# A change to a kernel

A Trainium2 kernel in raw Bass for eight cores. Each change is traced through the code before it is run; then its result is given, and at the end why.

## The inputs

The reference program's inputs, by name, type and shape, before any split over the cores:

~~~text
x: float32 [2, 2048, 512]
ctx_768: float32 [2, 77, 384]
L0_xattn_norm_g: float32 [512]
L0_xattn_norm_b: float32 [512]
L0_xattn_tnorm_g: float32 [384]
L0_xattn_tnorm_b: float32 [384]
L0_xattn_Wq: float32 [512, 512]
L0_xattn_bq: float32 [512]
L0_xattn_Wk: float32 [384, 512]
L0_xattn_bk: float32 [512]
L0_xattn_Wv: float32 [384, 512]
L0_xattn_bv: float32 [512]
L0_ffn_U1: float32 [512, 128]
L0_ffn_V1: float32 [128, 2048]
L0_ffn_b1: float32 [2048]
L0_ffn_U2: float32 [2048, 128]
L0_ffn_V2: float32 [128, 512]
L0_ffn_b2: float32 [512]
~~~

## The kernel

This version passes the check below. Parts that the changes do not touch are left out, as marked.

~~~python
from contextlib import ExitStack
import numpy as np
import concourse.bass as bass
from concourse import mybir
ALU = mybir.AluOpType
ACT = mybir.ActivationFunctionType
AX = mybir.AxisListType
F32 = mybir.dt.float32
F32R = mybir.dt.float32r
P = 128
CORES = 8
EPS = 1e-5
HEADS = 16
DMA = 16
VECS = (("ng", 4), ("nb", 4), ("tg", 3), ("tb", 3), ("bq", 4), ("bk", 4), ("b1", 16))
def xattn_ffn(nc, x, ctx, vecs, rows, Wq, Wk, Wv, U1, V1, U2, V2, out):
    TB, D = x.shape
    N, L = ctx.shape
    F = V1.shape[1]
    RANK = V2.shape[0]
    HD = D // HEADS
    DC, LC, FC, TT = D // P, L // P, F // P, TB // P
    J = P // HD
    G = HEADS // J
    TH = TB // 2
    FP = FC // 2
    SCALE = float(HD) ** -0.5
    RING = 3
    HOLD = 3
    assert TB == 512 and D == 512 and RANK == P and J == 4 and DC == G
    with ExitStack() as stack:
        def sb(name, shape, dt=F32):
            return stack.enter_context(nc.sbuf_tensor(name, shape, dt))
        def sem(name):
            return stack.enter_context(nc.semaphore(name))
# ... lines 36 to 50 left out
        qh = sb("qh", [P, G, TB], F32R)
        ql = sb("ql", [P, G, TB], F32R)
        kf = sb("kf", [P, G, N])
        kbd = sb("kbd", [P, G, J * N], F32R)
# ... lines 55 to 70 left out
        ident = sb("ident", [P, P])
# ... lines 72 to 93 left out
        for name, n in VECS:
            col[name] = vec[:, at:at + n]
            at += n
        quad = stack.enter_context(nc.psum_tensor("quad", [P, J, 512], F32))
        high = [stack.enter_context(nc.psum_tensor(f"bank{i}", [P, 512], F32))[:] for i in range(J, 8)]
        bank = [quad[:, i, :] for i in range(J)] + high
        ctx_bank, key_bank, val_bank, mean_bank = bank[5], bank[4], bank[6], bank[5]
        turn_bank = [bank[0:2], bank[4:6]]
        q_bank = [[bank[6], bank[7], bank[6], bank[7]], [bank[7], bank[6], bank[7], bank[6]]]
        max_bank = [bank[0:4], [bank[4], bank[5], bank[4], bank[5]]]
        turned_max = [bank[0], bank[7]]
        y_bank = [[bank[4], bank[5]], [bank[5], bank[0]]]
        sum_bank = [bank[6], bank[6]]
        yb_bank = [[bank[7], bank[4]], [bank[3], bank[0]]]
        back_bank = [[bank[1], bank[2]], [bank[5], bank[3]]]
        p_bank = [bank[7], bank[0]]
# ... lines 110 to 144 left out
        def half_cols(half):
            return slice(TH * half, TH * (half + 1))
        def tile_cols(t):
            return slice(P * t, P * (t + 1))
        block = stack.enter_context(nc.Block())
# ... lines 150 to 171 left out
            sp.wait_ge(out_done, DMA * TT)
        @block.tensor
        def _(pe):
            def warm_up(n):
                pe.wait_ge(ident_done, 1)
                for _ in range(n):
                    pe.matmul(bank[7][:, 0:P], ident[:], ident[:], start=True, stop=True)
            def turn_context():
                pe.wait_ge(ctx_norm, 1)
                for c in range(LC):
                    mm = pe.transpose(ctx_bank[:, N * c:N * (c + 1)], c_nrm[:, P * c:P * (c + 1)], ident[0:N, 0:N])
                mm.then_inc(ct_full, 1)
            def turn(t):
                half, i = divmod(t, 2)
                pe.wait_ge(norm_done, t + 1)
                if t == 2:
                    pe.wait_ge(ct_done, LC)
                    pe.wait_ge(kf_done, 1)
                for c in range(DC):
                    o = turn_bank[half][c // 2]
                    at = TH * (c % 2) + P * i
                    mm = pe.transpose(o[:, at:at + P], xn[:, t, P * c:P * (c + 1)], ident[:])
                    if c % 2 == 1:
                        mm.then_inc(xt_full, 1)
            def keys(c):
                pe.wait_ge(wk_in[c], DMA)
                pe.wait_ge(ct_done, c + 1)
                for g in range(G):
                    mm = pe.matmul(key_bank[:, N * g:N * (g + 1)], wk[:, c, P * g:P * (g + 1)], c_t[:, c, :],
                                   start=(c == 0 and g == 0), stop=(c == LC - 1 and g == G - 1))
                if c == LC - 1:
                    mm.then_inc(k_full, 1)
            def values(c):
                if c == 0:
                    pe.wait_ge(wv_in, DMA)
                    pe.wait_ge(q_lo, G - 1)
                mm = pe.matmul(val_bank[0:N, :], c_t[:, c, :], wv[:, c, :], start=(c == 0), stop=(c == LC - 1))
                if c == LC - 1:
                    mm.then_inc(v_full, 1)
            def mean_u1():
                pe.wait_ge(u1_sum, 1)
                pe.wait_ge(xth_done, DC)
                pe.wait_ge(xt_dve, 4)
                pe.matmul(mean_bank[:, 0:RANK], inv_d[:].to_broadcast([P, P]), u1_chunks[:], start=True,
                          stop=True).then_inc(mean_full, 1)
            def project_q(half, g):
                o = q_bank[half][g]
                n = G * half + g
# ... lines 220 to 223 left out
                if n >= 2:
                    pe.wait_ge(q_lo, G if n == G else n - 1)
                if half == 0:
                    for i, c in enumerate((0, 2, 1, 3)):
                        if g == 0:
                            pe.wait_ge(xt_dve if c >= 2 else xt_act, i // 2 + 1)
                        mm = pe.matmul(o[:, 0:TH], wq[:, g, P * c:P * (c + 1)], xt[:, c, 0:TH],
                                       start=(i == 0), stop=(i == DC - 1))
# ... lines 232 to 246 left out
            def max_pass(half, g, k):
                t, s = 2 * half + k, 2 * g + k
                pe.wait_ge(q_hi, G * half + g + 1)
                if half == 0 and s == 0:
                    pe.wait_ge(kbd_dve, 2)
                    pe.wait_ge(kbd_act, 2)
                if half == 1 and s == 0:
                    pe.wait_ge(u1_done, 1)
                deep = 4 if half == 0 else 2
                if s >= deep:
                    pe.wait_ge(max_done, 2 * G * half + s + 1 - deep)
                pe.matmul(max_bank[half][s % 4][:, 0:J * N], qh[:, g, tile_cols(t)], kbd[:, g, :],
                          start=True, stop=True).then_inc(max_full, 1)
            def turn_max(half):
                pe.wait_ge(max_done, 2 * G * (half + 1))
                if half == 1:
                    pe.wait_ge(q_lo, 2 * G)
                for k in range(2):
                    mm = pe.transpose(turned_max[half][:, P * k:P * (k + 1)], mneg[:, 2 * half + k, :], ident[:])
                mm.then_inc(mt_full, 1)
            def scores(half, pair):
                if half or pair:
                    pe.wait_ge(exp_done, G * half + 2 * pair)
                if pair == 0:
                    pe.wait_ge(mt_done, half + 1)
                    pe.wait_ge(q_lo, G * half + G)
                if half == 0 and pair == 0:
                    pe.wait_ge(select_done, 1)
# ... lines 275 to 291 left out
                mm.then_inc(sc_full, 1)
            def weights_values(half, g):
                pe.wait_ge(exp_done, G * half + (g + 1 if half == 0 or g < 2 else G))
                if half == 0 and g == 0:
                    pe.wait_ge(v_done, 1)
                    pe.wait_ge(ones_done, G)
                    pe.wait_ge(max_done, 4 * G)
                    pe.wait_ge(q_lo, 2 * G)
                if half == 1 and g == 0:
                    pe.wait_ge(rinv_done, 2)
                at = slice(TH * (g % 2), TH * (g % 2 + 1))
                for j in range(J):
                    hd = J * g + j
                    mm = pe.matmul(y_bank[half][g // 2][HD * j:HD * (j + 1), at], vs[:, HD * hd:HD * (hd + 1)],
                                   w[:, half, hd, :], start=True, stop=True)
                if g % 2:
                    mm.then_inc(y_full, 1)
                for j in range(J):
                    hd = J * g + j
                    mm = pe.matmul(sum_bank[half][HD * j:HD * (j + 1), 0:TH], ones[:, g, :], w[:, half, hd, :],
                                   start=(g == 0), stop=(g == G - 1))
                if g == G - 1:
                    mm.then_inc(sum_full, 1)
            def turn_y(half):
# ... lines 316 to 322 left out
                for k in range(2):
# ... lines 324 to 326 left out
                    mm.then_inc(yb_full, 1)
            def turn_back(t):
                half, k = divmod(t, 2)
                if half == 0:
                    pe.wait_ge(exp_done, 2 * G)
                pe.wait_ge(x1_done, t + 1)
                for c in range(DC):
                    mm = pe.transpose(back_bank[half][k][:, P * c:P * (c + 1)], x1[:, t, P * c:P * (c + 1)], ident[:])
                mm.then_inc(back_full, 1)
# ... lines 336 to 355 left out
            def hidden(half, pair):
                n = FP * half + pair
                if pair == 0:
                    pe.wait_ge(mid_hi, half + 1)
                if n == 0:
                    pe.wait_ge(v1_lo, 4)
                if n >= RING:
                    pe.wait_ge(gelu_done, 2 * (n + 1 - RING))
                for i in range(2):
                    cols = slice(P * (2 * pair + i), P * (2 * pair + i + 1))
                    o = h_bank[n % RING][:, TH * i:TH * (i + 1)]
                    pe.matmul(o, v1s[:, 0, cols], mid[:, 0, half_cols(half)], start=True, stop=False)
                    pe.matmul(o, v1s[:, 1, cols], mid[:, 0, half_cols(half)], start=False, stop=False)
                    if pair == 0:
                        pe.wait_ge(mid_done, half + 1)
                    mm = pe.matmul(o, v1s[:, 0, cols], mid[:, 1, half_cols(half)], start=False, stop=True)
                mm.then_inc(h_full, 1)
            def down2_hi(half, pair):
                n = FP * half + pair
                if half == 0:
                    pe.wait_ge(h_hi_act, pair + 1)
                else:
                    pe.wait_ge(h_hi_dve, pair + 1)
                if n == 0:
                    pe.wait_ge(u2_lo, 4)
                o = u2_bank[half][:, 0:TH]
                for i in range(2):
                    f = 2 * pair + i
                    for part in range(2):
                        pe.matmul(o, u2s[:, part, f, :], hs[0][:, n % HOLD, TH * i:TH * (i + 1)],
                                  start=(f == 0 and part == 0), stop=False)
            def down2_lo(half, pair):
                n = FP * half + pair
                o = u2_bank[half][:, 0:TH]
                pe.wait_ge(h_lo, n + 1)
                for i in range(2):
                    f = 2 * pair + i
                    mm = pe.matmul(o, u2s[:, 0, f, :], hs[1][:, n % HOLD, TH * i:TH * (i + 1)],
                                   start=False, stop=(f == FC - 1))
                mm.then_inc(h_used, 1)
            def up2(t):
# ... lines 397 to 400 left out
                pe.matmul(out_bank[t][:], mid2[:, 0, tile_cols(t)], v2s[:, 0, :], start=True, stop=False)
                pe.matmul(out_bank[t][:], mid2[:, 0, tile_cols(t)], v2s[:, 1, :], start=False, stop=False)
                pe.wait_ge(mid2_done, t + 1)
                pe.matmul(out_bank[t][:], mid2[:, 1, tile_cols(t)], v2s[:, 0, :], start=False, stop=True).then_inc(out_full, 1)
            warm_up(10)
            warm_up(1)
            turn_context()
            warm_up(1)
            warm_up(1)
            warm_up(1)
            warm_up(1)
            warm_up(1)
            keys(0)
            warm_up(1)
            keys(1)
            turn(0)
            turn(1)
            keys(2)
            project_q(0, 0)
            warm_up(1)
            project_q(0, 1)
            max_pass(0, 0, 0)
            project_q(0, 2)
            max_pass(0, 0, 1)
            turn(2)
            max_pass(0, 1, 0)
            max_pass(0, 1, 1)
            max_pass(0, 2, 0)
            turn(3)
            values(0)
            project_q(0, 3)
            max_pass(0, 2, 1)
            values(1)
            values(2)
            max_pass(0, 3, 0)
            mean_u1()
            max_pass(0, 3, 1)
            project_q(1, 0)
            project_q(1, 1)
            max_pass(1, 0, 0)
            turn_max(0)
            max_pass(1, 0, 1)
            project_q(1, 2)
            max_pass(1, 1, 0)
            scores(0, 0)
            max_pass(1, 1, 1)
            max_pass(1, 2, 0)
            project_q(1, 3)
            max_pass(1, 2, 1)
            max_pass(1, 3, 0)
            max_pass(1, 3, 1)
            scores(0, 1)
            turn_max(1)
            weights_values(0, 0)
            weights_values(0, 1)
            scores(1, 0)
            weights_values(0, 2)
            weights_values(0, 3)
            scores(1, 1)
            turn_y(0)
# ... lines 461 to 466 left out
            down1(0)
            spread_rstd(0)
            turn_y(1)
            hidden(0, 0)
            hidden(0, 1)
            hidden(0, 2)
            turn_back(2)
            hidden(0, 3)
            turn_back(3)
            hidden(0, 4)
            down2_hi(0, 0)
            down2_lo(0, 0)
            down2_hi(0, 1)
            hidden(0, 5)
            down2_lo(0, 1)
            down2_hi(0, 2)
            down2_lo(0, 2)
            down2_hi(0, 3)
            hidden(0, 6)
            down2_lo(0, 3)
            hidden(0, 7)
            down1(1)
            spread_rstd(1)
            down2_hi(0, 4)
            down2_lo(0, 4)
            down2_hi(0, 5)
            down2_lo(0, 5)
            down2_hi(0, 6)
            hidden(1, 0)
            hidden(1, 1)
            down2_lo(0, 6)
            hidden(1, 2)
            down2_hi(0, 7)
            hidden(1, 3)
            hidden(1, 4)
            down2_hi(1, 0)
            down2_lo(0, 7)
            down2_lo(1, 0)
            hidden(1, 5)
            down2_hi(1, 1)
            down2_lo(1, 1)
            hidden(1, 6)
            down2_hi(1, 2)
            down2_lo(1, 2)
            down2_hi(1, 3)
            down2_lo(1, 3)
            hidden(1, 7)
            up2(0)
            down2_hi(1, 4)
            down2_lo(1, 4)
            down2_hi(1, 5)
            down2_lo(1, 5)
            down2_hi(1, 6)
# ... lines 520 to 526 left out
        def _(act):
            def exp_table():
                act.wait_ge(consts, 1)
                act.activation(table[:], mhalf[:, 0:1], ACT.Exp)
            def gelu_table():
                act.activation(table[:], mhalf[:, 0:1], ACT.Gelu_apprx_tanh)
            def context():
                act.wait_ge(vec_in, DMA)
                act.wait_ge(ct_full, 1)
                for c in range(LC):
                    act.activation(c_t[:, c, :], ctx_bank[:, N * c:N * (c + 1)], ACT.Identity, bias=col["tb"][:, c:c + 1],
                                   scale=col["tg"][:, c:c + 1]).then_inc(ct_done, 1)
            def key_block(j):
                act.wait_ge(kh_done, 1)
                act.wait_ge(zeroed, 1)
                act.activation(kbd[HD * j:HD * (j + 1), :, N * j:N * (j + 1)], kh[HD * j:HD * (j + 1), :, :],
                               ACT.Copy).then_inc(kbd_act, 1)
            def turned():
                act.wait_ge(xt_full, 3)
                for c in range(2):
                    act.activation(xt[:, c, half_cols(0)], turn_bank[0][0][:, TH * c:TH * (c + 1)], ACT.Identity,
                                   bias=col["nb"][:, c:c + 1], scale=col["ng"][:, c:c + 1]).then_inc(xt_act, 1)
            def turned_hi(c):
                if c < 2:
                    act.wait_ge(xt_full, 7)
                else:
                    act.wait_ge(xt_dve, 4)
                act.activation(xth[:, c, :], turn_bank[1][c // 2][:, TH * (c % 2):TH * (c % 2 + 1)], ACT.Identity,
                               bias=col["nb"][:, c:c + 1], scale=col["ng"][:, c:c + 1]).then_inc(xth_done, 1)
            def query_weight_hi(g):
                act.wait_ge(wq_in[g], DMA)
                act.activation(wqs[:, 0, g, :], wq[:, g, :], ACT.Copy).then_inc(wq_hi, 1)
            def query(half, g):
                act.wait_ge(q_full, G * half + g + 1)
                act.activation(qh[:, g, half_cols(half)], q_bank[half][g][:, 0:TH], ACT.Identity,
                               bias=col["bq"][:, g:g + 1]).then_inc(q_hi, 1)
            def exponent(half, g):
                act.wait_ge(sc_full, 2 * half + g // 2 + 1)
                act.activation(w[:, half, J * g:J * (g + 1), :], quad[0:N, :, TH * (g % 2):TH * (g % 2 + 1)],
                               ACT.Exp).then_inc(exp_done, 1)
            def lift(half, i):
                act.wait_ge(y_full, 2 * half + i + 1)
                act.activation(yt[:, half, 2 * i:2 * i + 2, :], y_bank[half][i][:].rearrange("p (g t) -> p g t", g=2),
                               ACT.Copy).then_inc(yt_done, 1)
            def turned_back(t):
                half, k = divmod(t, 2)
                act.wait_ge(back_full, t + 1)
                if t == 0:
                    act.wait_ge(q_full, 2 * G)
                if t == 2:
                    act.wait_ge(p_full, 1)
                act.activation(xth[:, :, P * k:P * (k + 1)], back_bank[half][k][:].rearrange("p (c t) -> p c t", c=DC),
                               ACT.Copy).then_inc(x1t_done, 1)
            def down_weight_hi():
                act.wait_ge(u1_done, 1)
                act.activation(u1s[:, 0], u1[:], ACT.Copy).then_inc(u1_hi, 1)
            def copy_p(half):
                act.wait_ge(p_full, half + 1)
                act.activation(p_sb[:, half_cols(half)], p_bank[half][:, 0:TH], ACT.Copy).then_inc(p_copy, 1)
            def weight_hi(part):
                cols = slice(D * part, D * (part + 1))
                act.wait_ge(v1_in, DMA)
                act.activation(v1s[:, 0, cols], v1[:, cols], ACT.Copy).then_inc(v1_hi, 1)
            def weight3_hi():
                act.wait_ge(v2_in, DMA)
                act.activation(v2s[:, 0, :], v2[:], ACT.Copy).then_inc(v2_hi, 1)
            def weight2_hi(part):
                four = slice(4 * part, 4 * (part + 1))
                act.wait_ge(u2_in, DMA)
                act.wait_ge(q_full, G + part + 1)
                act.activation(u2s[:, 0, four, :], u2[:, four, :], ACT.Copy).then_inc(u2_hi, 1)
            def gelu(half, pair):
                n = FP * half + pair
                act.wait_ge(h_full, n + 1)
                if n >= 2:
                    act.wait_ge(h_lo, n - 1)
                for i in range(2):
                    f = 2 * pair + i
                    act.activation(h[:, n % 2, TH * i:TH * (i + 1)], h_bank[n % RING][:, TH * i:TH * (i + 1)],
                                   ACT.Gelu_apprx_tanh, bias=col["b1"][:, f:f + 1]).then_inc(gelu_done, 1)
            def round_h(pair):
                act.wait_ge(gelu_done, 2 * pair + 2)
                if pair >= HOLD:
                    act.wait_ge(h_used, pair + 1 - HOLD)
                act.activation(hs[0][:, pair % HOLD, :], h[:, pair % 2, :], ACT.Copy).then_inc(h_hi_act, 1)
            exp_table()
            context()
            query_weight_hi(0)
            turned()
            key_block(2)
            query(0, 0)
            key_block(3)
            query_weight_hi(1)
            query_weight_hi(2)
            query_weight_hi(3)
            query(0, 1)
            query(0, 2)
            turned_hi(0)
            turned_hi(1)
            turned_hi(2)
            turned_hi(3)
            query(0, 3)
            query(1, 0)
            query(1, 1)
            weight2_hi(0)
            weight2_hi(1)
            query(1, 2)
            weight_hi(0)
            exponent(0, 0)
            exponent(0, 1)
            query(1, 3)
            weight2_hi(2)
            weight_hi(1)
            exponent(0, 2)
            exponent(0, 3)
            lift(0, 0)
            weight3_hi()
            weight_hi(2)
            exponent(1, 0)
            exponent(1, 1)
            weight2_hi(3)
            lift(0, 1)
            exponent(1, 2)
            exponent(1, 3)
            lift(1, 0)
            weight_hi(3)
            down_weight_hi()
            turned_back(0)
            turned_back(1)
            lift(1, 1)
            copy_p(0)
            gelu_table()
            gelu(0, 0)
            round_h(0)
            gelu(0, 1)
            turned_back(2)
            round_h(1)
            gelu(0, 2)
            round_h(2)
            gelu(0, 3)
            round_h(3)
            gelu(0, 4)
            round_h(4)
            turned_back(3)
            gelu(0, 5)
            gelu(0, 6)
            round_h(5)
            copy_p(1)
            round_h(6)
            gelu(0, 7)
            round_h(7)
            gelu(1, 0)
            gelu(1, 1)
            gelu(1, 2)
            gelu(1, 3)
            gelu(1, 4)
            gelu(1, 5)
            gelu(1, 6)
            gelu(1, 7)
        @block.vector
        def _(dve):
            def select_sums():
                dve.wait_ge(ident_done, 1)
                dve.tensor_reduce(select_raw[:], ident[:].rearrange("p (j i) -> p i j", j=J)[:, 0:G, :], AX.X,
                                  ALU.add).then_inc(select_sum, 1)
            def context_stats():
                dve.wait_ge(ctx_in, DMA)
                dve.bn_stats(cst[:], c_raw[:]).then_inc(ctx_step, 1)
            def context_variance():
                dve.wait_ge(ctx_step, 1)
                dve.bn_aggr(cmv[:], cst[:]).then_inc(ctx_step, 1)
# ... lines 698 to 712 left out
            def keys_hi():
                dve.wait_ge(kf_done, 1)
                dve.tensor_copy(kh[:], kf[:]).then_inc(kh_done, 1)
            def key_block(j):
                dve.wait_ge(kh_done, 1)
                dve.wait_ge(zeroed, 1)
                dve.tensor_copy(kbd[HD * j:HD * (j + 1), :, N * j:N * (j + 1)],
                                kh[HD * j:HD * (j + 1), :, :]).then_inc(kbd_dve, 1)
# ... lines 721 to 723 left out
            def u1_centred():
                dve.wait_ge(mean_full, 1)
                dve.tensor_tensor(u1[:], u1[:], mean_bank[:, 0:RANK].unsqueeze(1).to_broadcast([P, DC, RANK]),
                                  ALU.subtract).then_inc(u1_done, 1)
            def values_out():
                dve.wait_ge(v_full, 1)
                dve.wait_ge(rowv_in, DMA)
                dve.tensor_tensor(vs[:], val_bank[0:N, :], row_v[:], ALU.add).then_inc(v_done, 1)
            def stats1(t):
                dve.wait_ge(x_in[t], DMA)
                dve.bn_stats(st1[:, t, :], xs[:, t, :]).then_inc(st1_done, 1)
            def aggregate1(t):
                dve.wait_ge(st1_done, t + 1)
                dve.bn_aggr(mv1[:, t, :], st1[:, t, :]).then_inc(mv1_done, 1)
            def variance1(t):
                dve.wait_ge(mv1_done, t + 1)
                dve.tensor_scalar(var1[:, t:t + 1], mv1[:, t, 1:2], 1.0 + EPS, EPS * EPS, ALU.mult, ALU.add).then_inc(ln1_var, 1)
            def normalise(t):
                dve.wait_ge(ln1_rstd, t + 1)
                dve.tensor_scalar(xn[:, t, :], xs[:, t, :], mv1[:, t, 0:1], rs1[:, t:t + 1], ALU.subtract,
                                  ALU.mult).then_inc(norm_done, 1)
            def turned(half):
                dve.wait_ge(xt_full, 4 * half + 4)
                for c in range(2, DC):
                    dve.tensor_scalar(xt[:, c, half_cols(half)], turn_bank[half][1][:, TH * (c - 2):TH * (c - 1)],
                                      col["ng"][:, c:c + 1], col["nb"][:, c:c + 1], ALU.mult, ALU.add).then_inc(xt_dve, 1)
            def turned_low(c):
                dve.wait_ge(xth_done, 2)
                dve.tensor_scalar(xt[:, c, TH:TB], turn_bank[1][0][:, TH * c:TH * (c + 1)],
                                  col["ng"][:, c:c + 1], col["nb"][:, c:c + 1], ALU.mult, ALU.add).then_inc(xt_dve, 1)
            def tokens_lo():
                dve.wait_ge(xth_done, DC)
                dve.wait_ge(xt_dve, 6)
                dve.tensor_tensor(xtl[:], xt[:, :, TH:TB], xth[:], ALU.subtract).then_inc(xtl_done, 1)
            def query_lo(half, g):
                n = G * half + g
                dve.wait_ge(q_hi, n + 1)
                dve.scalar_tensor_tensor(out=ql[:, g, half_cols(half)], in0=q_bank[half][g][:, 0:TH],
                                         scalar=col["bq"][:, g:g + 1], in1=qh[:, g, half_cols(half)], op0=ALU.add,
                                         op1=ALU.subtract).then_inc(q_lo, 1)
            def reduce_max(half, g, k):
                t, s = 2 * half + k, 2 * g + k
                if s == 0 and half == 0:
                    dve.wait_ge(zeroed, 2)
                dve.wait_ge(max_full, 2 * G * half + s + 1)
                dve.tensor_reduce(mneg[:, t, g:g + HD * (J - 1) + 1:HD],
                                  max_bank[half][s % 4][:, 0:J * N].rearrange("p (j n) -> p j n", j=J), AX.X, ALU.max,
                                  negate=True).then_inc(max_done, 1)
            def turned_max_copy(half):
                dve.wait_ge(mt_full, half + 1)
                dve.tensor_copy(mneg_t[:, half_cols(half)], turned_max[half][:, 0:TH]).then_inc(mt_done, 1)
            def sums_copy(half):
                dve.wait_ge(sum_full, half + 1)
                dve.tensor_copy(sums[:, half, :], sum_bank[half][:, 0:TH]).then_inc(sums_done, 1)
            def invert(half):
                dve.wait_ge(sb_full, half + 1)
                for k in range(2):
                    dve.reciprocal(rinv[:, 2 * half + k, :].rearrange("p (g j) -> p g j", j=J),
                                   sum_bank[half][:, P * k:P * (k + 1)].rearrange("p (j i) -> p i j", j=J)[:, 0:G, :]).then_inc(rinv_done, 1)
            def divide(t):
                half, k = divmod(t, 2)
                dve.wait_ge(rinv_done, t + 1)
                dve.wait_ge(yb_full, t + 1)
                dve.tensor_tensor(y[:, t, :].rearrange("p (h d) -> p h d", d=HD),
                                  yb_bank[half][k][:].rearrange("p (h d) -> p h d", d=HD),
                                  rinv[:, t, :].unsqueeze(2).to_broadcast([P, HEADS, HD]), ALU.mult).then_inc(div_done, 1)
            def residual(t):
                dve.wait_ge(div_done, t + 1)
                dve.tensor_tensor(x1[:, t, :], xs[:, t, :], y[:, t, :], ALU.add).then_inc(x1_done, 1)
            def stats2(t):
                dve.wait_ge(x1_done, t + 1)
                dve.bn_stats(st2[:, t, :], x1[:, t, :]).then_inc(st2_done, 1)
            def aggregate2(t):
                dve.wait_ge(st2_done, t + 1)
                dve.bn_aggr(mv2[:, t, :], st2[:, t, :]).then_inc(mv2_done, 1)
            def back_lo(t):
                half, k = divmod(t, 2)
                dve.wait_ge(x1t_done, t + 1)
                dve.tensor_tensor(xtl[:, :, P * k:P * (k + 1)], back_bank[half][k][:].rearrange("p (c t) -> p c t", c=DC),
                                  xth[:, :, P * k:P * (k + 1)], ALU.subtract).then_inc(x1l_done, 1)
            def variance2(half):
                two = slice(2 * half, 2 * half + 2)
                dve.wait_ge(mv2_done, 2 * half + 2)
                dve.tensor_scalar(var2[:, two], mv2[:, two, 1], EPS, None, ALU.add).then_inc(ln2_var, 1)
            def middle(half):
                cols = half_cols(half)
                dve.wait_ge(p_copy, half + 1)
                dve.wait_ge(rsb_full, half + 1)
                dve.tensor_tensor(mid_f[:, cols], rsb_bank[half][:, 0:TH], p_sb[:, cols], ALU.mult).then_inc(mid_f_done, 1)
            def middle_hi(half):
                cols = half_cols(half)
                dve.wait_ge(mid_f_done, half + 1)
                dve.tensor_copy(mid[:, 0, cols], mid_f[:, cols]).then_inc(mid_hi, 1)
            def middle_lo(half):
                cols = half_cols(half)
                dve.wait_ge(mid_hi, half + 1)
                dve.tensor_tensor(mid[:, 1, cols], mid_f[:, cols], mid[:, 0, cols], ALU.subtract).then_inc(mid_done, 1)
            def split_hi(pair):
                n = FP + pair
                dve.wait_ge(gelu_done, 2 * n + 2)
                dve.wait_ge(h_used, n + 1 - HOLD)
                dve.tensor_copy(hs[0][:, n % HOLD, :], h[:, n % 2, :]).then_inc(h_hi_dve, 1)
            def split(half, pair):
                n = FP * half + pair
                dve.wait_ge(h_hi_dve if half else h_hi_act, pair + 1)
                dve.tensor_tensor(hs[1][:, n % HOLD, :], h[:, n % 2, :], hs[0][:, n % HOLD, :],
                                  ALU.subtract).then_inc(h_lo, 1)
            def middle2(t):
                half = t // 2
                dve.wait_ge(h_used, FP * (half + 1))
                at = P * (t % 2)
                dve.tensor_copy(mid2[:, 0, tile_cols(t)], u2_bank[half][:, at:at + P]).then_inc(mid2_hi, 1)
            def middle2_lo(t):
                at = P * (t % 2)
                dve.wait_ge(mid2_hi, t + 1)
                dve.tensor_tensor(mid2[:, 1, tile_cols(t)], u2_bank[t // 2][:, at:at + P], mid2[:, 0, tile_cols(t)],
                                  ALU.subtract).then_inc(mid2_done, 1)
            def result(t):
                dve.wait_ge(x1b_done, t + 1)
                dve.wait_ge(out_full, t + 1)
                dve.tensor_tensor(xo[:, t, :], out_bank[t][:], x1b[:, t, :], ALU.add).then_inc(out_sum, 1)
            context_stats()
            context_variance()
            context_eps()
            stats1(0)
            context_normalise()
            aggregate1(0)
            stats1(1)
            variance1(0)
            key_bias()
            normalise(0)
            aggregate1(1)
            variance1(1)
            normalise(1)
            turned(0)
            keys_out()
            keys_hi()
            key_block(0)
            stats1(2)
            key_block(1)
            aggregate1(2)
            query_lo(0, 0)
            variance1(2)
            stats1(3)
            aggregate1(3)
            normalise(2)
            variance1(3)
            select_sums()
            query_lo(0, 1)
            reduce_max(0, 0, 0)
            normalise(3)
            query_lo(0, 2)
            reduce_max(0, 0, 1)
            reduce_max(0, 1, 0)
            turned(1)
            u1_sums()
            turned_low(0)
            turned_low(1)
            reduce_max(0, 1, 1)
            reduce_max(0, 2, 0)
            query_lo(0, 3)
            tokens_lo()
            values_out()
            reduce_max(0, 2, 1)
            u1_centred()
            reduce_max(0, 3, 0)
            reduce_max(0, 3, 1)
            query_lo(1, 0)
            reduce_max(1, 0, 0)
            turned_max_copy(0)
            reduce_max(1, 0, 1)
            query_lo(1, 1)
            reduce_max(1, 1, 0)
            query_lo(1, 2)
            reduce_max(1, 1, 1)
            reduce_max(1, 2, 0)
            reduce_max(1, 2, 1)
            query_lo(1, 3)
            reduce_max(1, 3, 0)
            reduce_max(1, 3, 1)
            turned_max_copy(1)
            sums_copy(0)
            invert(0)
            divide(0)
            divide(1)
            residual(0)
            residual(1)
            stats2(0)
            stats2(1)
            aggregate2(0)
            sums_copy(1)
            aggregate2(1)
            variance2(0)
            back_lo(0)
            back_lo(1)
            middle(0)
            middle_hi(0)
            invert(1)
            middle_lo(0)
            divide(2)
            residual(2)
            divide(3)
            residual(3)
            split(0, 0)
            stats2(2)
            aggregate2(2)
            split(0, 1)
            stats2(3)
            aggregate2(3)
            variance2(1)
            split(0, 2)
            split(0, 3)
            split(0, 4)
            split(0, 5)
            back_lo(2)
            back_lo(3)
            middle(1)
            middle_hi(1)
            middle_lo(1)
            split(0, 6)
            split(0, 7)
            split_hi(0)
            split(1, 0)
            split_hi(1)
            split(1, 1)
            middle2(0)
            split_hi(2)
            middle2(1)
            split(1, 2)
            split_hi(3)
            split(1, 3)
            split_hi(4)
            split(1, 4)
            middle2_lo(0)
            split_hi(5)
            split(1, 5)
            split_hi(6)
            split(1, 6)
            split_hi(7)
            middle2_lo(1)
            split(1, 7)
            result(0)
            middle2(2)
            middle2(3)
            middle2_lo(2)
            middle2_lo(3)
# ... lines 970 to 973 left out
        def _(pool):
            def constants():
                pool.memset(mhalf[:], -0.5).then_inc(consts, 1)
                pool.memset(ident[:], 0.0).then_inc(consts, 1)
                pool.memset(inv_d[:], 1.0 / D)
            def identity():
                pool.wait_ge(consts, 2)
                pool.affine_select(out=ident[:], in_=ident[:], compare_op=ALU.not_equal, fill=1.0, base=0,
                                   pattern=[[-1, P]], channel_multiplier=1).then_inc(ident_done, 1)
            def clear_keys():
                pool.memset(kbd[:].bitcast(F32), 0.0).then_inc(zeroed, 1)
            def clear_maxima():
                pool.memset(mneg[:], 0.0).then_inc(zeroed, 1)
# ... lines 987 to 989 left out
            def rstd1(t):
                pool.wait_ge(ln1_var, t + 1)
                pool.tensor_tensor(rs1[:, t:t + 1], var1[:, t:t + 1], mhalf[:, 0:1], ALU.pow).then_inc(ln1_rstd, 1)
            def rstd2(half):
                two = slice(2 * half, 2 * half + 2)
                pool.wait_ge(ln2_var, half + 1)
                pool.tensor_tensor(rs2[:, two], var2[:, two], mhalf[:], ALU.pow).then_inc(ln2_rstd, 1)
            def ones_columns():
                pool.memset(ones[:], 0.0).then_inc(zeroed, 1)
                pool.wait_ge(zeroed, 3)
                for g in range(G):
                    pool.memset(ones[:, g, g:g + 1], 1.0).then_inc(ones_done, 1)
            def selector():
                pool.wait_ge(select_sum, 1)
                pool.tensor_copy(select[:], select_raw[:].unsqueeze(2).to_broadcast([P, G, N])).then_inc(select_done, 1)
            def keys_lo():
                pool.wait_ge(kh_done, 1)
                pool.tensor_tensor(kl[:], kf[:], kh[:], ALU.subtract).then_inc(kl_done, 1)
            def down_weight_lo():
                pool.wait_ge(u1_hi, 1)
                pool.tensor_tensor(u1s[:, 1], u1[:], u1s[:, 0], ALU.subtract).then_inc(u1_lo, 1)
            def query_weight_lo(g):
                pool.wait_ge(wq_hi, g + 1)
                pool.tensor_tensor(wqs[:, 1, g, :], wq[:, g, :], wqs[:, 0, g, :], ALU.subtract).then_inc(wq_lo, 1)
            def weight_lo(part):
                cols = slice(D * part, D * (part + 1))
                pool.wait_ge(v1_hi, part + 1)
                pool.tensor_tensor(v1s[:, 1, cols], v1[:, cols], v1s[:, 0, cols], ALU.subtract).then_inc(v1_lo, 1)
            def weight3_lo():
                pool.wait_ge(v2_hi, 1)
                pool.tensor_tensor(v2s[:, 1, :], v2[:], v2s[:, 0, :], ALU.subtract).then_inc(v2_lo, 1)
            def weight2_lo(part):
                four = slice(4 * part, 4 * (part + 1))
                pool.wait_ge(u2_hi, part + 1)
                pool.tensor_tensor(u2s[:, 1, four, :], u2[:, four, :], u2s[:, 0, four, :], ALU.subtract).then_inc(u2_lo, 1)
            def bias2(t):
                if t == 0:
                    pool.wait_ge(rowo_in, DMA)
                pool.wait_ge(x1_done, t + 1)
                pool.tensor_tensor(x1b[:, t, :], x1[:, t, :], row_o[:], ALU.add).then_inc(x1b_done, 1)
            constants()
            identity()
            context_rstd()
            rstd1(0)
            clear_keys()
            rstd1(1)
            query_weight_lo(0)
            rstd1(2)
            clear_maxima()
            rstd1(3)
            ones_columns()
            query_weight_lo(1)
            keys_lo()
            query_weight_lo(2)
            selector()
            weight2_lo(0)
            query_weight_lo(3)
            weight_lo(0)
            weight2_lo(1)
            down_weight_lo()
            weight3_lo()
            weight2_lo(2)
            weight_lo(1)
            weight_lo(2)
            bias2(0)
            weight2_lo(3)
            weight_lo(3)
            rstd2(0)
            bias2(1)
            rstd2(1)
            bias2(2)
            bias2(3)
def build():
    nc = bass.Bass("TRN2", target_bir_lowering=False, num_devices=CORES)
    shapes = [("x", (512, 512)), ("ctx", (77, 384)), ("vecs", (P, sum(n for _, n in VECS))), ("rows", (1, 1024)),
              ("Wq", (4, P, 512)), ("Wk", (P, 3, 512)), ("Wv", (P, 3, 512)), ("U1", (P, 4, 128)), ("V1", (P, 2048)),
              ("U2", (P, 16, 128)), ("V2", (P, 512))]
    args = [nc.dram_tensor(f"in_{n}", s, F32, kind="ExternalInput").ap() for n, s in shapes]
    args.append(nc.dram_tensor("out", (512, 512), F32, kind="ExternalOutput").ap())
    xattn_ffn(nc, *args)
    return nc
def kernel(**inputs):
# ... lines 1072 to 1075 left out
    B, T, D = x.shape
    per_batch = CORES // B
    TB = T // per_batch
# ... lines 1079 to 1097 left out
~~~

## The check

Each version is built for the chip and then run in the instruction-level simulator with its race detector on. The run must end, and the outputs must be finite and agree with the reference within bounds. A version can fail by a data race, a semaphore race, a deadlock, NaN or inf, wrong values, a read of memory that it has not written, or a refusal by the build. The simulator fills memory that was never written with NaN and refuses most reads of bytes that still belong to an earlier tile. The race detector takes semaphore waits and drains, with what follows from them, as order. Queue order serves between TensorE's matmuls and transposes, except in the row-tile case below; on another engine it does not order a compute instruction's write after an earlier compute instruction's read, whatever the distance. It also counts as data races, when nothing orders them, two engines on one PSUM bank and 32-partition quadrant, reads included; two matmuls from different row tiles of one tiling mode into one bank and quadrant; and two Pool instructions in which different Q7 cores both read or both write the same 16 partitions, the cores being counted from each operand's start partition. A wait on an engine's compute instruction covers its earlier compute instructions. Most reads of SBUF or PSUM bytes last written under another tensor's name are refused, padding included.

## Change 1, to the kernel above

~~~diff
--- before.py
+++ after.py
@@ -97,10 +97,10 @@
         quad = stack.enter_context(nc.psum_tensor("quad", [P, J, 512], F32))
         high = [stack.enter_context(nc.psum_tensor(f"bank{i}", [P, 512], F32))[:] for i in range(J, 8)]
         bank = [quad[:, i, :] for i in range(J)] + high
-        ctx_bank, key_bank, val_bank, mean_bank = bank[5], bank[4], bank[6], bank[5]
+        ctx_bank, key_bank, val_bank, mean_bank = bank[5], bank[4], bank[7], bank[5]
         turn_bank = [bank[0:2], bank[4:6]]
-        q_bank = [[bank[6], bank[7], bank[6], bank[7]], [bank[7], bank[6], bank[7], bank[6]]]
-        max_bank = [bank[0:4], [bank[4], bank[5], bank[4], bank[5]]]
+        q_bank = [[bank[7], bank[6], bank[7], bank[6]], [bank[6], bank[7], bank[6], bank[7]]]
+        max_bank = [2 * bank[0:4], 3 * bank[4:6] + 2 * [bank[5]]]
         turned_max = [bank[0], bank[7]]
         y_bank = [[bank[4], bank[5]], [bank[5], bank[0]]]
         sum_bank = [bank[6], bank[6]]
@@ -175,7 +175,7 @@
             def warm_up(n):
                 pe.wait_ge(ident_done, 1)
                 for _ in range(n):
-                    pe.matmul(bank[7][:, 0:P], ident[:], ident[:], start=True, stop=True)
+                    pe.matmul(bank[2][:, 0:P], ident[:], ident[:], start=True, stop=True)
             def turn_context():
                 pe.wait_ge(ctx_norm, 1)
                 for c in range(LC):
@@ -252,10 +252,10 @@
                     pe.wait_ge(kbd_act, 2)
                 if half == 1 and s == 0:
                     pe.wait_ge(u1_done, 1)
-                deep = 4 if half == 0 else 2
+                deep = 4 if half == 0 else 2 if s < 6 else 1
                 if s >= deep:
                     pe.wait_ge(max_done, 2 * G * half + s + 1 - deep)
-                pe.matmul(max_bank[half][s % 4][:, 0:J * N], qh[:, g, tile_cols(t)], kbd[:, g, :],
+                pe.matmul(max_bank[half][s][:, 0:J * N], qh[:, g, tile_cols(t)], kbd[:, g, :],
                           start=True, stop=True).then_inc(max_full, 1)
             def turn_max(half):
                 pe.wait_ge(max_done, 2 * G * (half + 1))
@@ -295,8 +295,10 @@
                 if half == 0 and g == 0:
                     pe.wait_ge(v_done, 1)
                     pe.wait_ge(ones_done, G)
+                    pe.wait_ge(max_done, 2 * G + 5)
+                    pe.wait_ge(q_lo, 2 * G - 1)
+                if half == 0 and g == 2:
                     pe.wait_ge(max_done, 4 * G)
-                    pe.wait_ge(q_lo, 2 * G)
                 if half == 1 and g == 0:
                     pe.wait_ge(rinv_done, 2)
                 at = slice(TH * (g % 2), TH * (g % 2 + 1))
@@ -404,54 +406,54 @@
                 pe.matmul(out_bank[t][:], mid2[:, 1, tile_cols(t)], v2s[:, 0, :], start=False, stop=True).then_inc(out_full, 1)
             warm_up(10)
             warm_up(1)
+            warm_up(1)
+            warm_up(1)
             turn_context()
             warm_up(1)
             warm_up(1)
             warm_up(1)
             warm_up(1)
-            warm_up(1)
+            turn(0)
             keys(0)
             warm_up(1)
             keys(1)
-            turn(0)
             turn(1)
             keys(2)
             project_q(0, 0)
-            warm_up(1)
             project_q(0, 1)
             max_pass(0, 0, 0)
             project_q(0, 2)
+            turn(2)
             max_pass(0, 0, 1)
-            turn(2)
             max_pass(0, 1, 0)
             max_pass(0, 1, 1)
             max_pass(0, 2, 0)
             turn(3)
+            max_pass(0, 2, 1)
+            project_q(0, 3)
             values(0)
-            project_q(0, 3)
-            max_pass(0, 2, 1)
             values(1)
+            mean_u1()
             values(2)
             max_pass(0, 3, 0)
-            mean_u1()
             max_pass(0, 3, 1)
             project_q(1, 0)
             project_q(1, 1)
             max_pass(1, 0, 0)
+            max_pass(1, 0, 1)
             turn_max(0)
-            max_pass(1, 0, 1)
             project_q(1, 2)
             max_pass(1, 1, 0)
+            max_pass(1, 1, 1)
             scores(0, 0)
-            max_pass(1, 1, 1)
             max_pass(1, 2, 0)
+            max_pass(1, 2, 1)
             project_q(1, 3)
-            max_pass(1, 2, 1)
             max_pass(1, 3, 0)
+            scores(0, 1)
             max_pass(1, 3, 1)
-            scores(0, 1)
+            weights_values(0, 0)
             turn_max(1)
-            weights_values(0, 0)
             weights_values(0, 1)
             scores(1, 0)
             weights_values(0, 2)
@@ -470,47 +472,47 @@
             hidden(0, 0)
             hidden(0, 1)
             hidden(0, 2)
+            hidden(0, 3)
+            down2_hi(0, 0)
             turn_back(2)
-            hidden(0, 3)
-            turn_back(3)
             hidden(0, 4)
-            down2_hi(0, 0)
             down2_lo(0, 0)
             down2_hi(0, 1)
             hidden(0, 5)
             down2_lo(0, 1)
+            turn_back(3)
+            hidden(0, 6)
             down2_hi(0, 2)
             down2_lo(0, 2)
-            down2_hi(0, 3)
-            hidden(0, 6)
-            down2_lo(0, 3)
-            hidden(0, 7)
             down1(1)
             spread_rstd(1)
+            down2_hi(0, 3)
+            down2_lo(0, 3)
             down2_hi(0, 4)
             down2_lo(0, 4)
+            hidden(0, 7)
             down2_hi(0, 5)
+            hidden(1, 0)
+            hidden(1, 1)
             down2_lo(0, 5)
             down2_hi(0, 6)
-            hidden(1, 0)
-            hidden(1, 1)
             down2_lo(0, 6)
             hidden(1, 2)
             down2_hi(0, 7)
+            down2_lo(0, 7)
             hidden(1, 3)
             hidden(1, 4)
             down2_hi(1, 0)
-            down2_lo(0, 7)
             down2_lo(1, 0)
-            hidden(1, 5)
             down2_hi(1, 1)
             down2_lo(1, 1)
+            down2_hi(1, 2)
+            hidden(1, 5)
+            down2_lo(1, 2)
             hidden(1, 6)
-            down2_hi(1, 2)
-            down2_lo(1, 2)
             down2_hi(1, 3)
+            hidden(1, 7)
             down2_lo(1, 3)
-            hidden(1, 7)
             up2(0)
             down2_hi(1, 4)
             down2_lo(1, 4)
@@ -611,71 +613,71 @@
                 act.activation(hs[0][:, pair % HOLD, :], h[:, pair % 2, :], ACT.Copy).then_inc(h_hi_act, 1)
             exp_table()
             context()
-            query_weight_hi(0)
             turned()
             key_block(2)
+            key_block(3)
             query(0, 0)
-            key_block(3)
-            query_weight_hi(1)
-            query_weight_hi(2)
-            query_weight_hi(3)
             query(0, 1)
             query(0, 2)
+            query_weight_hi(0)
+            query_weight_hi(1)
             turned_hi(0)
+            query_weight_hi(2)
             turned_hi(1)
+            query(0, 3)
             turned_hi(2)
             turned_hi(3)
-            query(0, 3)
+            weight_hi(0)
             query(1, 0)
+            query_weight_hi(3)
             query(1, 1)
-            weight2_hi(0)
-            weight2_hi(1)
+            weight3_hi()
             query(1, 2)
-            weight_hi(0)
             exponent(0, 0)
             exponent(0, 1)
             query(1, 3)
-            weight2_hi(2)
             weight_hi(1)
+            weight2_hi(0)
+            weight_hi(2)
+            weight2_hi(1)
             exponent(0, 2)
             exponent(0, 3)
             lift(0, 0)
-            weight3_hi()
-            weight_hi(2)
+            weight_hi(3)
             exponent(1, 0)
             exponent(1, 1)
-            weight2_hi(3)
+            weight2_hi(2)
             lift(0, 1)
             exponent(1, 2)
             exponent(1, 3)
-            lift(1, 0)
-            weight_hi(3)
             down_weight_hi()
             turned_back(0)
             turned_back(1)
+            gelu_table()
+            weight2_hi(3)
+            lift(1, 0)
             lift(1, 1)
             copy_p(0)
-            gelu_table()
             gelu(0, 0)
             round_h(0)
             gelu(0, 1)
-            turned_back(2)
             round_h(1)
             gelu(0, 2)
+            gelu(0, 3)
+            turned_back(2)
             round_h(2)
-            gelu(0, 3)
             round_h(3)
+            turned_back(3)
             gelu(0, 4)
             round_h(4)
-            turned_back(3)
             gelu(0, 5)
+            copy_p(1)
+            round_h(5)
             gelu(0, 6)
-            round_h(5)
-            copy_p(1)
             round_h(6)
             gelu(0, 7)
+            gelu(1, 0)
             round_h(7)
-            gelu(1, 0)
             gelu(1, 1)
             gelu(1, 2)
             gelu(1, 3)
@@ -767,7 +769,7 @@
                     dve.wait_ge(zeroed, 2)
                 dve.wait_ge(max_full, 2 * G * half + s + 1)
                 dve.tensor_reduce(mneg[:, t, g:g + HD * (J - 1) + 1:HD],
-                                  max_bank[half][s % 4][:, 0:J * N].rearrange("p (j n) -> p j n", j=J), AX.X, ALU.max,
+                                  max_bank[half][s][:, 0:J * N].rearrange("p (j n) -> p j n", j=J), AX.X, ALU.max,
                                   negate=True).then_inc(max_done, 1)
             def turned_max_copy(half):
                 dve.wait_ge(mt_full, half + 1)
@@ -844,14 +846,15 @@
                 dve.tensor_tensor(xo[:, t, :], out_bank[t][:], x1b[:, t, :], ALU.add).then_inc(out_sum, 1)
             context_stats()
             context_variance()
+            select_sums()
             context_eps()
             stats1(0)
+            aggregate1(0)
             context_normalise()
-            aggregate1(0)
-            stats1(1)
             variance1(0)
             key_bias()
             normalise(0)
+            stats1(1)
             aggregate1(1)
             variance1(1)
             normalise(1)
@@ -859,8 +862,8 @@
             keys_out()
             keys_hi()
             key_block(0)
+            key_block(1)
             stats1(2)
-            key_block(1)
             aggregate1(2)
             query_lo(0, 0)
             variance1(2)
@@ -868,38 +871,37 @@
             aggregate1(3)
             normalise(2)
             variance1(3)
-            select_sums()
             query_lo(0, 1)
             reduce_max(0, 0, 0)
             normalise(3)
-            query_lo(0, 2)
             reduce_max(0, 0, 1)
             reduce_max(0, 1, 0)
+            reduce_max(0, 1, 1)
+            query_lo(0, 2)
             turned(1)
+            turned_low(0)
             u1_sums()
-            turned_low(0)
             turned_low(1)
-            reduce_max(0, 1, 1)
-            reduce_max(0, 2, 0)
             query_lo(0, 3)
             tokens_lo()
+            reduce_max(0, 2, 0)
             values_out()
+            u1_centred()
             reduce_max(0, 2, 1)
-            u1_centred()
             reduce_max(0, 3, 0)
             reduce_max(0, 3, 1)
             query_lo(1, 0)
             reduce_max(1, 0, 0)
+            reduce_max(1, 0, 1)
             turned_max_copy(0)
-            reduce_max(1, 0, 1)
             query_lo(1, 1)
             reduce_max(1, 1, 0)
-            query_lo(1, 2)
             reduce_max(1, 1, 1)
             reduce_max(1, 2, 0)
+            query_lo(1, 2)
             reduce_max(1, 2, 1)
+            reduce_max(1, 3, 0)
             query_lo(1, 3)
-            reduce_max(1, 3, 0)
             reduce_max(1, 3, 1)
             turned_max_copy(1)
             sums_copy(0)
@@ -909,58 +911,58 @@
             residual(0)
             residual(1)
             stats2(0)
+            aggregate2(0)
             stats2(1)
-            aggregate2(0)
-            sums_copy(1)
             aggregate2(1)
             variance2(0)
             back_lo(0)
             back_lo(1)
+            sums_copy(1)
             middle(0)
+            invert(1)
             middle_hi(0)
-            invert(1)
             middle_lo(0)
             divide(2)
+            divide(3)
             residual(2)
-            divide(3)
+            stats2(2)
+            split(0, 0)
+            split(0, 1)
             residual(3)
-            split(0, 0)
-            stats2(2)
             aggregate2(2)
-            split(0, 1)
             stats2(3)
+            split(0, 2)
             aggregate2(3)
             variance2(1)
-            split(0, 2)
             split(0, 3)
             split(0, 4)
-            split(0, 5)
             back_lo(2)
             back_lo(3)
             middle(1)
+            split(0, 5)
             middle_hi(1)
             middle_lo(1)
             split(0, 6)
+            split_hi(0)
             split(0, 7)
-            split_hi(0)
             split(1, 0)
             split_hi(1)
+            split_hi(2)
             split(1, 1)
             middle2(0)
-            split_hi(2)
-            middle2(1)
+            middle2_lo(0)
             split(1, 2)
             split_hi(3)
+            middle2(1)
+            middle2_lo(1)
             split(1, 3)
             split_hi(4)
             split(1, 4)
-            middle2_lo(0)
             split_hi(5)
             split(1, 5)
             split_hi(6)
             split(1, 6)
             split_hi(7)
-            middle2_lo(1)
             split(1, 7)
             result(0)
             middle2(2)
@@ -1030,34 +1032,34 @@
             constants()
             identity()
             context_rstd()
+            clear_keys()
             rstd1(0)
-            clear_keys()
             rstd1(1)
-            query_weight_lo(0)
             rstd1(2)
             clear_maxima()
             rstd1(3)
-            ones_columns()
+            query_weight_lo(0)
             query_weight_lo(1)
-            keys_lo()
+            weight_lo(0)
             query_weight_lo(2)
             selector()
-            weight2_lo(0)
+            keys_lo()
             query_weight_lo(3)
-            weight_lo(0)
-            weight2_lo(1)
             down_weight_lo()
             weight3_lo()
-            weight2_lo(2)
+            ones_columns()
             weight_lo(1)
             weight_lo(2)
+            weight_lo(3)
+            weight2_lo(0)
+            weight2_lo(1)
+            weight2_lo(2)
+            rstd2(0)
             bias2(0)
+            bias2(1)
             weight2_lo(3)
-            weight_lo(3)
-            rstd2(0)
-            bias2(1)
+            bias2(2)
             rstd2(1)
-            bias2(2)
             bias2(3)
 def build():
     nc = bass.Bass("TRN2", target_bir_lowering=False, num_devices=CORES)
~~~

### Trace

1. Hunks in the diff's order.
- Banks: `val_bank` goes from bank 6 to 7, and `q_bank` swaps 6 and 7 in both halves. `max_bank` becomes two eight-entry lists, half 1 being [4,5,4,5,4,5,5,5].
- `warm_up`: writes bank 2 in place of bank 7.
- `max_pass`: `deep` is 1 for half 1 with s >= 6, and the index is `s`. `reduce_max` takes the same index.
- `weights_values`: the first group waits on `max_done` 13 and `q_lo` 7. The third waits on `max_done` 16.
- PE order: turn, max_pass, values, mean_u1, turn_max, scores, hidden, down2 and down1 calls move.
- ACT order: weight roundings move; `down_weight_hi` and `turned_back` now precede `lift(1, 0)`.
- DVE order: select_sums, stats, query_lo, reduce_max, sums_copy, split, middle calls move.
- Pool order: `clear_keys` is earlier, `ones_columns` now follows `down_weight_lo` and `weight3_lo`, and the weight2_lo calls are late.

2. Maximum banks, half 0. `2 * bank[0:4]` gives 0,1,2,3,0,1,2,3, which equals the old `s % 4`. At s=4 the wait is `max_done` 1, and at s=7 it is 4, so each bank's earlier reader is finished.
Half 1: s=2 uses bank 4 and waits for 8+2+1-2 = 9, the s=0 reduction. s=5 uses bank 5 and waits for 12, which covers s=3. s=6 uses bank 5, last used by s=5, and waits for 8+6+1-1 = 14, which is s=5 done. s=7 waits for 15. No conflict.

3. Does `weights_values(0, 0)` enter bank 4 too early? The last bank-4 maximum in half 1 is s=4, reduced at `max_done` 13, and `pe.wait_ge(max_done, 2 * G + 5)` is 13. Bank 5 is first written at g=2, behind 16. `sum_bank[0]` is bank 6. In half 1 `q_bank` uses 6 at g=0 and 2, and the g=2 reader `query_lo(1, 2)` is the seventh `q_lo`; the wait is 2*4-1 = 7. `query_lo` itself waits on `q_hi`, so ACT's read is covered too. `turn_max(1)` writes bank 7 behind `q_lo` 8. These close.

4. Values in bank 7. In half 0, bank 7 holds g=0 and g=2. `pe.wait_ge(q_lo, G - 1)` is 3, hence `query_lo(0, 2)` is done, while `project_q(0, 3)` uses bank 6. Bank 7 is next taken by `project_q(1, 1)`. Before the change, values and `project_q(1, 1)` also shared one bank, 6. The wait that guards this may be in the omitted part of project_q, so the point rests on an unseen line. As for `warm_up`, bank 2 has no other user until `max_pass(0, 1, 0)`, on the same TensorE queue.

5. Early order. `turn(0)` before `keys(0)` needs `norm_done` 1. DVE reaches `normalise(0)` without any wait on keys in the printed lines; key_bias and the context functions are partly left out. `select_sums` waits on `ident_done`, which Pool raises second in its list. `turn(2)` waits for `ct_done` 3 and `kf_done` 1; the DVE calls before `normalise(2)` need q_hi 1 and stats only. `turn(3)` needs `normalise(3)`, behind `reduce_max(0, 0, 0)`, whose `max_full` 1 comes from an earlier PE call. `mean_u1` needs `xth_done` 4: ACT reaches `turned_hi(3)` after `query(0, 3)`, whose product precedes `mean_u1` on PE. No cycle appears there.

6. Pool's waits in the new order. `query_weight_lo(0)` and `(1)` need `wq_hi` 1 and 2. `weight_lo(0)` needs `v1_hi` 1, from ACT `weight_hi(0)` before `query(1, 0)`. `query_weight_lo(2)` needs `wq_hi` 3, then `selector` and `keys_lo` follow. `query_weight_lo(3)` needs `wq_hi` 4, which ACT gives just after `query(1, 0)`. All of that is reachable from the printed side.
Next stands `down_weight_lo`: `pool.wait_ge(u1_hi, 1)`. Who raises `u1_hi`? The printed increment is in `down_weight_hi`: `act.activation(u1s[:, 0], u1[:], ACT.Copy).then_inc(u1_hi, 1)`. ACT calls it once.

7. Where is that call in ACT's new list? After `exponent(0, 3)`, `lift(0, 0)`, `weight_hi(3)`, `exponent(1, 0)`, `exponent(1, 1)`, `weight2_hi(2)`, `lift(0, 1)`, `exponent(1, 2)` and `exponent(1, 3)`. ACT's stream is in order, so each wait must be met first.
`lift(0, 0)` waits for `y_full` 0+0+1 = 1, which `weights_values(0, 1)` raises (`if g % 2`). `exponent(1, 0)` waits for `sc_full` 3, from `scores(1, 0)`. On PE both stand after `weights_values(0, 0)`.

8. What does `weights_values(0, 0)` wait for? Among others, `pe.wait_ge(ones_done, G)`, that is 4. The printed increments are the four memsets in `ones_columns`, `pool.memset(ones[:, g, g:g + 1], 1.0).then_inc(ones_done, 1)`. In Pool's new list, `ones_columns` comes after `down_weight_lo` and `weight3_lo`.
The chain: PE at `weights_values(0, 0)` holds for `ones_done` 4; Pool at `down_weight_lo` holds for `u1_hi` 1; ACT at `lift(0, 0)` holds for `y_full` 1; that needs PE to pass `weights_values(0, 0)`. This is a closed cycle.
Does any second increment break it? `y_full` is raised only in `weights_values`. `ones` is also the stationary operand of the sums, so its four columns must precede them. In the old order `ones_columns` came right after `rstd1(3)`, with no such dependency. The cycle is independent of timing.

9. Does anything fail sooner? `zeroed` is raised by `clear_keys`, `clear_maxima` and then the ones memset; key_block wants 1 and reduce_max wants 2, and the order of the first two is kept. `weight3_hi` and `weight_hi(0)` write disjoint buffers. `scores(0, 0)` has `mt_done`, `q_lo` 4 and `select_done`, all raised before Pool stops. `exponent(0, g)` reads the quad banks after `sc_full`. No race shows.

10. Later parts, briefly. `split_hi(2)` has n=10 and needs `gelu_done` 22; `gelu(1, 2)` needs `h_lo` 9, which `split(1, 0)` gives before it. It also needs `h_used` 8, from `down2_lo(0, 7)`, moved ahead of it. `gelu(1, 0)` before `round_h(7)` writes h slot 0 while the rounding reads slot 1. These close, but the run does not get there.

11. The bank reassignment holds in the printed waits, but for the reuse of bank 7 after the values, which rests on an unseen line. The fault found is the cycle of step 8, met on every schedule: Pool stops before `ones_columns`, PE stops in `weights_values(0, 0)`, ACT stops in `lift(0, 0)`, and DVE then starves at `sums_copy(0)` if not before. The forecast is a deadlock.

Verdict before the run: it deadlocks (chance of passing: 2 in 100).

### Result

The version deadlocked.

~~~text
DeadlockException: Deadlock detected!
simulate(): machine quiescent with 5 timeline(s) still parked — deadlock:
  Core 0: PE waits for PL, PL waits for ACT, ACT waits for PE.
  Core 0: PE is stuck at I-368 (EventSemaphore, just before kernel.py:307): ones_done (Sem124) is 0 and must be >= 4. PL I-1388 (Memset, kernel.py:1003) would add 1, but comes 6 instructions after I-1382, where PL is stuck; 3 more instructions would add to it.
  Core 0: PL is stuck at I-1382 (EventSemaphore, just before kernel.py:1012): u1_hi (Sem182) is 0 and must be >= 1. ACT I-955 (Activation, kernel.py:584) would add 1, but comes 18 instructions after I-937, where ACT is stuck.
  Core 0: ACT is stuck at I-937 (EventSemaphore, just before kernel.py:571): y_full (Sem165) is 0 and must be >= 1. PE I-387 (Matmult, kernel.py:307) would add 1, but comes 19 instructions after I-368, where PE is stuck; 3 more instructions would add to it.
  Core 0: DVE is stuck at I-1189 (EventSemaphore, just before kernel.py:776): mt_full (Sem161) is 1 and must be >= 2. PE I-382 (Matmult, kernel.py:265) would add 1, but comes 14 instructions after I-368, where PE is stuck.
  Core 0: SP is stuck at I-66 (EventSemaphore, just before kernel.py:171): out_sum (Sem205) is 0 and must be >= 1. DVE I-1329 (TensorTensor, kernel.py:846) would add 1, but comes 140 instructions after I-1189, where DVE is stuck; 3 more instructions would add to it.
~~~

## Trying a fix

Steps 6 to 8 found it: ones_done is 0 of 4 at PE I-368, u1_hi 0 of 1 at PL I-1382, y_full 0 of 1 at ACT I-937. The repair is to run ones_columns before down_weight_lo; keeping the other reorderings makes that one move enough.

~~~diff
--- before.py
+++ after.py
@@ -1046,7 +1046,7 @@
             keys_lo()
             query_weight_lo(3)
+            ones_columns()
             down_weight_lo()
             weight3_lo()
-            ones_columns()
             weight_lo(1)
             weight_lo(2)
~~~

Pool now raises ones_done to 4 before it waits for u1_hi. PE can then pass weights_values(0, 0), raise y_full, and release ACT towards down_weight_hi. The memsets still follow clear_keys and clear_maxima, so zeroed keeps its counts 1, 2 and 3. The printed waits of the later split, gelu and down2 calls close. The main risk is a second fault in banks or waits of left-out lines, such as h_bank, u2_bank or rsb_bank, which the stopped run never reached. Chance of passing: 82 in 100.

The patched version passed the check.

The run confirms that the ring is gone and that no second fault shows, in the banks of left-out lines either; the patched version was not run on a chip. The patch cures the fault and adds no wait. It gives up only the change's placing of `ones_columns` behind `down_weight_lo` and `weight3_lo`. By the printed waits, moving `down_weight_hi` ahead of `lift(0, 0)` on ACT would also open the ring (not run).

## Why change 1 failed

The rule comes from the code and the message: each engine meets its waits in program order, so a needed increment behind a wait that depends on it never comes. Before the change, `ones_columns` stood ahead of `down_weight_lo`, which kept `ones_done` free of `u1_hi`. A chip would hang too: the Trainium skill's page on debugging hangs names an unsatisfiable set of semaphore waits as a cause.

The trace in hindsight. The forecast of a deadlock was right, by the reported cause. Step 8 decided it, built on steps 6 and 7.

Step 5 is false in "need q_hi 1 and stats only": before `normalise(2)` DVE also waits in `turned(0)` for `xt_full` 4 and in `key_block` for `zeroed` 1, among others.

Step 11's "starves at `sums_copy(0)` if not before" is hedged and not false, but it missed the place: DVE parks one call earlier, in `turned_max_copy(1)`, since `turn_max(1)` now follows `weights_values(0, 0)`.

Step 9's "all raised before Pool stops" is a guess about timing for `mt_done`. The printed waits bear it out for `select_done`, which `selector` raises ahead of `down_weight_lo`, and for `q_lo` 4, which `project_q(1, 0)` needs before ACT can raise `wq_hi` 4. For `mt_done`, the result shows only that PE got past `scores(0, 0)`.

Step 4 leaned on left-out lines of `project_q`, step 5 on left-out DVE bodies. The patched version keeps the bank 7 choice and the DVE order and passes, which settles both doubts for the checker.

To carry over. When calls are reordered on several engines' queues, take each wait on the moved calls and each wait on what they raise, and follow it to the call that raises it, then to every wait ahead of that call on its own engine, until the chain ends or closes.
